# A change to a kernel

A Trainium2 kernel in Tile. Each change is traced through the code before it is run; then its result is given, and at the end why.

## The inputs

From the reference program:

~~~python
kernel_name = 'mk_conv_attn_hybrid_d2_conv_nchw256_9d83c4'
~~~

The reference program's inputs, by name, type and shape:

~~~text
x: float32 [4, 256, 32, 32]
L0_conv_norm_w: float32 [256]
L0_conv_norm_b: float32 [256]
L0_conv_skip_scale: float32 [1]
L0_conv_m_inw: float32 [4, 256, 64]
L0_conv_m_convw: float32 [4, 128, 4]
L0_conv_m_convb: float32 [4, 128]
L0_conv_m_xpw: float32 [4, 36, 128]
L0_conv_m_dtw: float32 [4, 128, 4]
L0_conv_m_dtb: float32 [4, 128]
L0_conv_m_alog: float32 [4, 128, 16]
L0_conv_m_d: float32 [4, 128]
L0_conv_m_outw: float32 [4, 64, 128]
L0_conv_qdw_w: float32 [4, 64, 3]
L0_conv_qdw_b: float32 [4]
L0_conv_qpw_w: float32 [4, 4, 1]
L0_conv_qpw_b: float32 [4]
L0_conv_rdw_w: float32 [256, 1, 3]
L0_conv_rdw_b: float32 [256]
L0_conv_rpw_w: float32 [256, 256, 1]
L0_conv_rpw_b: float32 [256]
L0_conv_fdw_w: float32 [512, 1, 3]
L0_conv_fdw_b: float32 [512]
L0_conv_fpw_w: float32 [256, 512, 1]
L0_conv_fpw_b: float32 [256]
L0_conv_lc_w: float32 [256, 1, 3]
L0_conv_lc_b: float32 [256]
L0_conv_attn_inw: float32 [768, 256]
L0_conv_attn_inb: float32 [768]
L0_conv_attn_outw: float32 [256, 256]
L0_conv_attn_outb: float32 [256]
L0_conv_lgn_w: float32 [256]
L0_conv_lgn_b: float32 [256]
L0_conv_fc_w: float32 [256, 512]
L0_conv_fc_b: float32 [256]
L0_conv_dwc_w: float32 [256, 1, 3, 3]
L0_conv_dwc_b: float32 [256]
L0_conv_proj_w: float32 [256, 256]
L0_conv_proj_b: float32 [256]
L1_attn_Wq: float32 [256, 256]
L1_attn_bq: float32 [256]
L1_attn_Wk: float32 [256, 256]
L1_attn_bk: float32 [256]
L1_attn_Wv: float32 [256, 256]
L1_attn_bv: float32 [256]
L1_ffn_gate_w: float32 [256, 16]
L1_ffn_gate_b: float32 [16]
L1_ffn_w1: float32 [16, 256, 512]
L1_ffn_w2: float32 [16, 256, 512]
L1_ffn_w3: float32 [16, 512, 256]
~~~

## The kernel

This version passes the check below. Parts that the changes do not touch are left out, as marked.

~~~python
import contextlib
import numpy as np
import concourse.bacc as bacc
import concourse.bass as bass
import concourse.tile as tile
from concourse import mybir
from concourse.bass_utils import run_bass_kernel_spmd
F32 = mybir.dt.float32
BF16 = mybir.dt.bfloat16
AF = mybir.ActivationFunctionType
ALU = mybir.AluOpType
AX = mybir.AxisListType
PSUM = bass.MemoryType.PSUM
B, C, HH, WW = 4, 256, 32, 32
N = HH * WW
NP = N + 2
P = 128
CT = C // P
NT = N // P
NB, DM, DIN, DS, DTR, K = 4, 64, 128, 16, 4, 4
NH, HD = 8, 32
NE, HID = 16, 512
DB, XL = P // DS, K - 1
# ... lines 24 to 30 left out
EPS = 1e-5
QSCALE = 1.0 / HD**0.5
# ... lines 33 to 43 left out
def _pack(i):
# ... lines 45 to 49 left out
    def cols(a):
# ... lines 51 to 99 left out
    pick = np.zeros((3, 32 // DB, DB, 32 // DB, DS, DB), np.float32)
# ... lines 101 to 103 left out
    grp = np.kron(np.eye(16, dtype=np.float32), np.full((8, 8), 1.0 / (8 * N), np.float32))
# ... lines 105 to 120 left out
        self.keys = [("bank", id(self))]
        self.ops = []
class Plan:
    LATENCY = {"PE": 250, "DVE": 130, "ACT": 150, "POOL": 150, "SP": 100}
    def __init__(self):
        self.main, self.fill, self.low = {}, {}, {}
        self.writer, self.readers = {}, {}
        self.banks, self.position, self.count = [], -1, 0
        self.group, self.side = None, None
    def bank(self):
        bank = Bank()
        self.alive = getattr(self, "alive", [])
        self.alive.append(bank)
        return bank
    @contextlib.contextmanager
    def beside(self, first, last, low=False):
        self.group, self.side = [], self.low if low else self.fill
        yield
        for i, op in enumerate(self.group):
            op["at"] = first + (last - first) * i / len(self.group)
        self.group = None
    def add(self, engine, ns, emit, reads=(), writes=(), bank=None, take=False, give=False, pos=None, lag=0):
        reads, writes = list(reads), list(writes)
        banks = bank if isinstance(bank, list) else [] if bank is None else [bank]
        for bank in banks:
            (reads if give or engine != "PE" else writes).extend(bank.keys)
        deps = []
        for k in reads:
            if k in self.writer:
                deps.append(self.writer[k])
        for k in writes:
            deps.extend(self.readers.get(k, ()))
            if k in self.writer:
                deps.append(self.writer[k])
        op = dict(
            engine=engine, ns=ns, emit=emit, deps=deps, banks=banks, take=take, give=give, pos=pos, lag=lag,
            end=None, at=None, n=self.count,
        )
        self.count += 1
        for bank in banks:
            bank.ops.append(op)
        for k in reads:
            self.readers.setdefault(k, []).append(op)
        for k in writes:
            self.writer[k], self.readers[k] = op, []
        if self.group is None:
            self.main.setdefault(engine, []).append(op)
        else:
            self.group.append(op)
            self.side.setdefault(engine, []).append(op)
        return op
    def run(self):
        time = dict.fromkeys(self.LATENCY, 0.0)
        free = [0.0] * len(self.banks)
        taken = {"main": 0, "fill": 0, "low": 0}
        kinds = {"main": self.main, "fill": self.fill, "low": self.low}
# ... lines 177 to 180 left out
        def start(op, kind):
# ... lines 182 to 186 left out
            if op["take"]:
                n = len(op["banks"])
                open_ = sorted(f for f in free if f is not None)
                most = 3 if kind == "main" else 2 if kind == "fill" or not self.main.get("PE") else 1
# ... lines 191 to 193 left out
                todo, seen = [o for bank in op["banks"] for o in bank.ops], {op["n"]}
# ... lines 195 to 212 left out
        while left:
            choices = []
            for e in time:
                m = best(self.main.get(e, ()), "main", 6, lambda op: True)
                f = best(self.fill.get(e, ()), "fill", 40, lambda op: op["at"] <= self.position)
                low = best(self.low.get(e, ()), "low", 40, lambda op: op["at"] <= self.position)
                if m is None or f is None:
                    pick, kind = (f, "fill") if m is None else (m, "main")
                else:
                    late = self.position - f[1]["at"]
                    if e == "PE":
# ... lines 224 to 226 left out
                    else:
                        is_main = True
                    pick, kind = (m, "main") if is_main else (f, "fill")
                if low is not None and (pick is None or low[0] + (0 if e == "DVE" and kind == "fill" else low[1]["ns"]) <= pick[0] + 100):
                    pick, kind = low, "low"
                if pick is not None:
                    choices.append((pick[0], pick[1]["n"], e, kind, pick[1]))
            if not choices:
                nxt = [op["at"] for k in ("fill", "low") for ops in kinds[k].values() for op in ops if op["at"] > self.position]
                assert nxt, "the plan has a circle"
                self.position = min(nxt)
                continue
            t, _, e, kind, op = min(choices, key=lambda c: c[:2])
            for bank in op["banks"] if op["take"] else ():
                i = min((f, i) for i, f in enumerate(free) if f is not None)[1]
                free[i] = None
                bank.t, bank.i, bank.kind = self.banks[i], i, kind
                taken[kind] += 1
            op["emit"]()
            op["end"] = t + op["ns"] + op["lag"]
            time[e] = t + op["ns"]
            for bank in op["banks"] if op["give"] else ():
                free[bank.i] = op["end"] + self.LATENCY[e]
                taken[bank.kind] -= 1
            if op["pos"] is not None:
                self.position = max(self.position, op["pos"])
            kinds[kind][e].remove(op)
            left -= 1
        self.time = time
def body(tc, g, out):
    nc = tc.nc
    act, mm = nc.scalar.activation, nc.tensor.matmul
    ts, tt, stt = nc.vector.tensor_scalar, nc.vector.tensor_tensor, nc.vector.scalar_tensor_tensor
    HALVES = (slice(0, 512), slice(512, 1024))
    def pool(name, bufs, **kw):
        return tc.tile_pool(name=name, bufs=bufs, **kw)
    with pool("const", 1) as cp, pool("dram", 1, space=bass.MemoryType.DRAM) as drp, contextlib.ExitStack() as late:
        def load(name, shape, src=None, where=None):
            t = (where or cp).tile(shape, F32, tag=name, name=name)
            nc.sync.dma_start(out=t, in_=g[name] if src is None else src)
            return t
        cst = load("const", [P, 7 * P - DB + NE + TT + NTILE + 1])
        ident, grp, avg = cst[:, 0:P], cst[:, P : 2 * P], cst[:, 2 * P : 3 * P]
        c0 = 3 * P
        iota = cst[:, c0 : c0 + NE]
        before, ones = cst[:, c0 + NE : c0 + NE + P], cst[:, c0 + NE + P : c0 + NE + 2 * P]
        c0 += NE + 2 * P
        tok2, itile, ipart = cst[:, c0 : c0 + TT], cst[:, c0 + TT : c0 + TT + NTILE], cst[:, c0 + TT + NTILE : c0 + TT + NTILE + 1]
        strip = cst[:, c0 + TT + NTILE + 1 :]
        vec = load("vec", [P, VCOLS])
        def V(name, j=0, n=1):
            return vec[:, VOFF[name] + j : VOFF[name] + j + n]
        eps = cp.tile([P, 1], F32, tag="eps", name="eps")
# ... lines 280 to 318 stand in the diff
            t = xmp.tile([P, CT, XL + N + 1], F32, tag=f"xm{b}", name=f"xm{b}")
            nc.gpsimd.memset(t[:, :, 0:XL], 0.0)
            nc.gpsimd.memset(t[:, :, XL + N :], 0.0)
            XM.append(t)
        NJ = DIN // DB
        order = [(nb, b) for b in range(B) for nb in range(NB)]
        NBLK = NJ * len(order)
        with pool("mconst", 1) as mc, pool("front", 1) as fp, pool("dts", 2, space=bass.MemoryType.DRAM) as dsp, pool(
            "mps", 1, space=PSUM
        ) as mps:
            m_cu = mc.tile([P, CT, K, DIN], F32, tag="m_cu", name="m_cu")
            m_wdt = mc.tile([P, NB, DIN], F32, tag="m_wdt", name="m_wdt")
            pick = mc.tile([96, 32 // DB, P], BF16, tag="pick", name="pick")
            aneg = mc.tile([P, NB * DS], F32, tag="aneg", name="aneg")
            def block(nb, b):
                q0 = (nb % 2) * DM
                return slice(q0, q0 + DM), XM[b][q0 : q0 + DM, nb // 2]
            def big():
                return mps.tile([P, N], F32, tag="mm", name="mm")
            def front(n):
                nb, b = order[n]
                rows_in, xb = block(nb, b)
                r = state[n] = {}
                def project(part):
                    if part == 0:
                        r["pu"] = big()
                    h = HALVES[part // 2]
                    for k in range(part % 2 * 2, part % 2 * 2 + 2):
                        mm(r["pu"][:, h], m_cu[rows_in, nb // 2, k], xb[:, k + h.start : k + h.stop], start=k == 0, stop=k == K - 1)
                def silu():
                    r["u"] = fp.tile([P, N], F32, tag="u", name="u", bufs=3)
                    act(r["u"], r["pu"], AF.Silu, bias=V("convb", nb), scale=1.0)
                def project_dt():
                    r["pdt"] = big()
                    for h in HALVES:
                        mm(r["pdt"][:, h], m_wdt[:, nb, :], r["u"][:, h], start=True, stop=True)
                def exps():
                    e = r["e"] = fp.tile([P, N], F32, tag="e", name="e")
                    dt = r["dt"] = fp.tile([P, N], F32, tag="dt", name="dt")
                    act(e, r["pdt"], AF.Abs, bias=V("dtb", nb), scale=1.0)
                    act(dt, r["pdt"], AF.Relu, bias=V("dtb", nb), scale=1.0)
                    act(e, e, AF.Exp, scale=-1.0)
                    act(r["pdt"], e, AF.Identity, bias=one, scale=1.0)
                def rest():
                    stt(r["e"], r["pdt"], -1.0, r["e"], ALU.add, ALU.subtract)
                def log():
                    act(r["pdt"], r["pdt"], AF.Ln)
                    nc.gpsimd.tensor_tensor(r["dt"], r["dt"], r["e"], ALU.subtract)
                def dt_out():
                    tt(r["dt"], r["dt"], r["pdt"], ALU.add)
                    r["ds"] = dsp.tile([NJ, DB, N], F32, tag="ds", name="ds")
                    nc.sync.dma_start(out=r["ds"].rearrange("j d n -> (j d) n"), in_=r["dt"])
                def times_u():
                    nc.gpsimd.tensor_tensor(r["e"], r["dt"], r["u"], ALU.mult)
                def part1():
                    p = r["parts"] = fp.tile([P, 3, N], BF16, tag="parts", name="parts")
                    nc.scalar.copy(p[:, 0], r["e"])
                    nc.gpsimd.tensor_tensor(r["e"], r["e"], p[:, 0], ALU.subtract)
                def part2():
                    p = r["parts"]
                    nc.scalar.copy(p[:, 1], r["e"])
                    nc.gpsimd.tensor_tensor(p[:, 2], r["e"], p[:, 1], ALU.subtract)
                def turn():
                    dq = dsp.tile([P, 3, N], BF16, tag="dq", name="dq")
                    nc.sync.dma_start(out=dq, in_=r["parts"])
                    U = r["U"] = fp.tile([96, 4, N], BF16, tag="U", name="U", bufs=2)
                    for q in range(3):
                        nc.sync.dma_start(out=U[32 * q : 32 * q + 32], in_=dq.rearrange("(t c) q n -> q c t n", c=32)[q])
                def spread(c):
                    p = big()
                    for h in HALVES:
                        mm(p[:, h], m_bc[:, nb, c * P : (c + 1) * P], r["u"][:, h], start=True, stop=True)
                    t = r["BC"[c]] = fp.tile([P, N], F32, tag=f"bc{c}", name=f"bc{c}", bufs=2)
                    nc.scalar.copy(t, p)
                return [(i - 5, lambda i=i: project(i)) for i in range(4)] + [
                    (-1, silu), (0, project_dt), (1, exps), (3, rest), (4, log), (5, dt_out), (6, times_u),
                    (8, part1), (8, lambda: spread(0)), (9, lambda: spread(1)), (10, part2), (11, turn),
                ]
            def gate(n):
                nb, b = order[n]
                rows_in, xb = block(nb, b)
                p = big()
                for h in HALVES:
                    mm(p[:, h], m_in[rows_in, nb // 2, DIN:], xb[:, XL + h.start : XL + h.stop], start=True, stop=True)
                state[n]["sz"] = fp.tile([P, N], F32, tag="sz", name="sz")
                act(state[n]["sz"], p, AF.Silu)
            def gated(n):
                nb, b = order[n]
                u = state[n]["u"]
                stt(u, u, V("dd", nb), state[n]["pY"], ALU.mult, ALU.add)
                nc.gpsimd.tensor_tensor(u, u, state[n]["sz"], ALU.mult)
            def project_out(n):
                nb, b = order[n]
                rows_out, xb = block(nb, b)
                po = state[n]["po"] = big()
                for h in HALVES:
                    mm(po[rows_out, h], m_out[:, nb, :], state[n]["u"][:, h], start=True, stop=True)
            def store(n):
                nb, b = order[n]
                rows_out, xb = block(nb, b)
# ... lines 419 to 476 stand in the diff
            fpw = load("fpw", [P, 2 * CT, C])
            inw = load("inw", [P, CT, 3 * C])
            outw = load("outw", [P, CT, C])
            fcw = load("fcw", [P, 2 * CT, C])
            projw = load("projw", [P, CT, C])
            wq, wk, wv = (load(n, [P, CT, C]) for n in ("wq", "wk", "wv"))
            gw = load("gw", [P, CT, NE])
            rows = load("rows", [P, 2 * C + NE], g["rows"].partition_broadcast(P))
            with pool("scan", 4) as sp, pool("yps", 1, space=PSUM) as yps, pool("dps", 2, space=PSUM) as dps:
                dAs, dBus, hss = {}, {}, {}
                def fetch(t):
                    if t < NBLK:
                        dAs[t] = sp.tile([P, N], F32, tag="dA", name="dA", bufs=5)
                        nc.sync.dma_start(out=dAs[t], in_=state[t // NJ]["ds"][t % NJ].unsqueeze(0).to_broadcast([DS, DB, N]))
                def decay(t):
                    if t < NBLK:
                        c = order[t // NJ][0] * NJ + t % NJ
                        act(dAs[t], dAs[t], AF.Exp, scale=aneg[:, c : c + 1])
                def select(t):
                    if t < NBLK:
                        j = t % NJ
                        dBus[t] = dps.tile([P, N], F32, tag="dBu", name="dBu")
                        for h in HALVES:
                            mm(dBus[t][:, h], pick[:, j % 4], state[t // NJ]["U"][:, j // 4, h], start=True, stop=True)
                def add_up(t):
                    if 0 <= t < NBLK:
                        r, j, hs = state[t // NJ], t % NJ, hss.pop(t)
                        if j == 0:
                            r["pY"] = yps.tile([P, N], F32, tag="y", name="pY")
                        for h in HALVES:
                            mm(r["pY"][:, h], strip[:, P - DB - j * DB : 2 * P - DB - j * DB], hs[:, h], start=j == 0, stop=j == NJ - 1)
                with tc.manual_schedule():
                    for t in range(4):
                        fetch(t)
                    for t in range(3):
                        decay(t)
                    for t in range(2):
                        select(t)
                    for t in range(NBLK + 9):
                        n, j = t // NJ, t % NJ
                        if t < NBLK:
                            r = state[n]
                            dBu = dBus.pop(t)
                            tt(dBu, dBu, r["B"], ALU.mult)
                            hs = hss[t] = sp.tile([P, N], F32, tag="hs", name="hs")
                            nc.vector.tensor_tensor_scan(hs, dAs.pop(t), dBu, 0.0, ALU.mult, ALU.add)
                            nc.gpsimd.tensor_tensor(hs, hs, r["C"], ALU.mult)
                        if j == 2 and n > 0:
                            gated(n - 1)
                        select(t + 2)
                        add_up(t - 2)
                        fetch(t + 4)
                        decay(t + 3)
                        for ahead in (1, 2):
                            if n + ahead < len(order):
                                for i, step in fronts[n + ahead]:
                                    if i == j - (ahead - 1) * NJ:
                                        step()
# ... lines 535 to 538 left out
                        if n < len(order) and j == 10:
                            gate(n)
        X = [t[:, :, XL : XL + N] for t in XM]
        plan = Plan()
# ... lines 543 to 547 left out
        with pool("sets", 1) as wp, pool("work", 1) as kp, pool("ps2", 1, space=PSUM) as ps:
            sets, wbufs = [], []
            for s in range(2):
                both = [wp.tile([P, 2 * CT * n], F32, tag=f"b{s}{j}", name=f"b{s}{j}") for j, n in enumerate((N, NP))]
                bufs = [t.rearrange("p (j k n) -> p j k n", j=2, k=CT)[:, j] for t in both for j in range(2)]
# ... lines 553 to 555 left out
                for t in bufs[2:]:
                    nc.gpsimd.memset(t[:, :, 0:1], 0.0)
                    nc.gpsimd.memset(t[:, :, NP - 1 : NP], 0.0)
                sets.append(bufs)
            XI = (HH + 2) * (WW + 2)
            misc = kp.tile([P, N + XI + NP], F32, tag="misc", name="misc")
            rstd, q12 = misc[:, :N], misc[:96, N + XI :]
            xi = misc[:, N : N + XI].rearrange("p (a b) -> p a b", a=HH + 2)
            nc.gpsimd.memset(misc[:, N:], 0.0)
            wbufs.append(misc[:, : 2 * CT * HID + HID // P * C])
# ... lines 566 to 572 left out
            S = [ps.tile([P, N], F32, tag=f"s{i}", name=f"s{i}") for i in range(2)]
            plan.banks = [ps.tile([P, 512], F32, tag=f"k{i}", name=f"k{i}") for i in range(4)]
# ... lines 575 to 577 left out
            def BK(b, j, ks=range(CT), hs=range(2)):
                return [(b % 2, j, k, h) for k in ks for h in hs]
            def keys_of(b, j):
                return lambda ks=range(CT), hs=range(2): BK(b, j, ks, hs)
            def KX(b, ks=range(CT), hs=range(2)):
                return [("x", b, k, h) for k in ks for h in hs]
            add = plan.add
            def taps(b, dst, dkeys, src, skeys, wname, bname, k):
                add("DVE", 810, lambda: ts(dst, src[:, 1 : 1 + N], V(wname, 3 * k + 1), V(bname, k), ALU.mult, ALU.add), skeys, dkeys)
                for o in (0, 2):
                    add(
                        "DVE", 1270, lambda o=o: stt(dst, src[:, o : o + N], V(wname, 3 * k + o), dst, ALU.mult, ALU.add),
                        skeys + dkeys, dkeys,
                    )
            def matmuls(bank, w, m, parts, h, keys):
                for i in range(0, len(parts), 2):
                    def emit(i=i):
                        for k in (i, i + 1):
                            mm(bank.t, w[:, k, m * P : (m + 1) * P], parts[k][:, HALVES[h]], start=k == 0, stop=k == len(parts) - 1)
                    add("PE", 1720, emit, keys[i] + keys[i + 1], (), bank, take=i == 0)
            def prepare():
                bank = plan.bank()
                def bias():
                    for m in range(CT):
                        for k in range(CT):
                            mm(bank.t[:, m : m + 1], fcw[:, CT + k, m * P : (m + 1) * P], V("outb", k), start=k == 0, stop=k == CT - 1)
                add("PE", 600, bias, ["fcw"], (), bank, take=True)
                add("DVE", 150, lambda: tt(fcb, bank.t[:, 0:2], V("fc_b", 0, 2), ALU.add), (), ["fcb"], bank, give=True)
                banks = [plan.bank() for _ in range(CT)]
                def fold():
                    for i in range(CT):
                        for k in range(CT):
                            mm(banks[i].t[:, 0:C], outw[:, k, i * P : (i + 1) * P], fcw[:, CT + k, :], start=k == 0, stop=k == CT - 1)
                add("PE", 1800, fold, ["fcw"], (), banks, take=True)
                for i in range(CT):
                    add("DVE", 400, lambda i=i: nc.vector.tensor_copy(fcw[:, CT + i, :], banks[i].t[:, 0:C]), (), ["fcw"], banks[i], give=True)
                def centre():
                    nc.vector.tensor_reduce(wmean, fcw, AX.X, ALU.add)
                    ts(wmean, wmean, 1.0 / C, None, ALU.mult)
                    tt(fcw, fcw, wmean.unsqueeze(2).to_broadcast([P, 2 * CT, C]), ALU.subtract)
                add("DVE", 2600, centre, ["fcw"], ["fcw"])
                mean = plan.bank()
                add("PE", 300, lambda: mm(mean.t[:, 0:2], avg, fcb, start=True, stop=True), ["fcb"], (), mean, take=True)
                def centre_bias():
                    for m in range(CT):
                        tt(fcb, fcb, mean.t[:, m : m + 1].to_broadcast([P, CT]), ALU.subtract)
                add("DVE", 300, centre_bias, ["fcb"], ["fcb"], mean, give=True)
                pb = plan.bank()
                def proj_bias():
                    for m in range(CT):
                        for k in range(CT):
                            mm(pb.t[:, m : m + 1], projw[:, k, m * P : (m + 1) * P], V("norm_b", k), start=k == 0, stop=k == CT - 1)
# ... lines 630 to 633 left out
            def ahead_of(b):
# ... lines 635 to 641 left out
                for h in range(2):
# ... lines 643 to 647 left out
                    def shifted(h=h, bank=bank):
                        for j in range(3):
                            rows_j, c0 = slice(32 * j, 32 * j + NB), HALVES[h].start + 2 - j
                            act(
                                q12[rows_j, c0 : c0 + 512], bank.t[rows_j], AF.Identity,
                                bias=V("qdw_b")[rows_j] if j == 1 else 0.0, scale=1.0,
# ... lines 654 to 669 left out
                    add("POOL", 2350, lambda k=k: nc.gpsimd.tensor_tensor(X[b][:, k], X[b][:, k], buf[1][:, k], ALU.mult), BK(b, 1, [k]), KX(b, [k]))
# ... lines 671 to 681 left out
                xs, xm2 = mid(b, 3), mid(b, 2)
# ... lines 683 to 692 left out
                parts = mid(b, 1) + mid(b, 0)
# ... lines 694 to 701 left out
                for m in range(2 * CT):
                    for h in range(2):
# ... lines 704 to 706 left out
                        add(
                            "ACT", 580, lambda m=m, h=h, j=j, k=k, bank=bank: act(
                                mid(b, j)[k][:, HALVES[h]], bank.t, AF.Identity,
                                bias=inbq[:, m : m + 1] if m < CT else V("inb", m), scale=QSCALE if m < CT else 1.0,
# ... lines 711 to 728 left out
            def attention(n):
                per = 2 * CT * NT
                def where(n):
# ... lines 732 to 745 left out
                            "DVE", 1220, lambda i=i, u=u: nc.vector.tensor_reduce(nms[u], S[i], AX.X, ALU.max, negate=True),
# ... lines 747 to 754 left out
                def turn(i):
                    b, qt, k, two = where(n - 1)
                    u, m = (2 * (n - 1) + i) % 4, (n - 1) // 2 % 2
                    for half in range(2):
# ... lines 759 to 764 left out
                        dst = pTs[m][half][:, 2 * two + i]
                        on_act = half == 0 or (i == 1 and n % 2 == 0)
                        add(
                            "ACT" if on_act else "DVE", 580 if on_act else 690,
                            lambda dst=dst, bank=bank, on_act=on_act: (nc.scalar.copy if on_act else nc.vector.tensor_copy)(dst, bank.t),
                            (), [("pT", m, half, two, i)], bank, give=True,
                        )
                def weigh():
# ... lines 773 to 785 left out
                    dst = mid(b, 2)[k][:, qt * P : (qt + 1) * P]
                    keys = BK(b, 2, [k], [qt // 4])
# ... lines 788 to 797 left out
            def normalised(parts, keys, sq, sqkeys, r, rkey, groups, last=False):
                for hs in groups:
                    cols = slice(HALVES[hs[0]].start, HALVES[hs[-1]].stop)
# ... lines 801 to 803 left out
                    banks = {h: plan.bank() for h in hs}
                    def var(hs=hs, banks=banks):
                        for h in hs:
                            for k in range(CT):
                                mm(banks[h].t, avg, sq[k][:, HALVES[h]], start=k == 0, stop=k == CT - 1)
                    add("PE", 1720 * n, var, sqkeys(hs=hs), (), list(banks.values()), take=True)
                    def first(hs=hs, cols=cols, banks=banks):
                        for h in hs:
                            act(r[:, HALVES[h]], banks[h].t, AF.Ln, bias=eps, scale=1.0)
                        act(r[:, cols], r[:, cols], AF.Exp, scale=-0.5)
                    add("ACT", 2600 + 1150 * n, first, [k for x in banks.values() for k in x.keys], [rkey])
                    tmp = sq[0]
# ... lines 816 to 828 left out
            def after_of(b):
# ... lines 830 to 846 left out
                parts = [X[b][:, k] for k in range(CT)] + oT
                for h in range(2):
                    for m in range(CT):
                        bank = plan.bank()
                        keys = [KX(b, [k], [h]) + ["fcw"] for k in range(CT)] + [BK(b, 2, [k], [h]) for k in range(CT)]
# ... lines 852 to 878 left out
                for k in range(CT):
# ... lines 880 to 885 left out
                    for j in range(9):
                        def conv(k=k, j=j):
                            d3 = xd[k].rearrange("p (h w) -> p h w", h=HH)
                            src = xi[:, j // 3 : j // 3 + HH, j % 3 : j % 3 + WW]
# ... lines 890 to 895 left out
                for h in range(2):
                    bank = plan.bank()
                    def mean(h=h, bank=bank):
                        for k in range(CT):
                            mm(bank.t, avg, xd[k][:, HALVES[h]], start=k == 0, stop=k == CT - 1)
# ... lines 901 to 937 left out
            def centred(src, skeys, dst, dkeys, hs):
                for h in hs:
                    bank = plan.bank()
                    def mean(h=h, bank=bank):
                        for k in range(CT):
                            mm(bank.t, avg, src[k][:, HALVES[h]], start=k == 0, stop=k == CT - 1)
# ... lines 944 to 949 left out
            def v_of(b):
                t, keys = homes[b]["v"]
                return (lambda j: t[j // HT][:, j % HT * C : (j % HT + 1) * C]), (lambda j: keys([j // HT]))
            def l1_before(b):
# ... lines 954 to 957 left out
                for what, w, bias in (("q", wq, "bq"), ("k", wk, "bk")):
                    dst, dk = home[what]
# ... lines 960 to 968 left out
                for u in range(NT // 2):
# ... lines 970 to 976 left out
                    dst = homes[b]["v"][0][u // 2][:, u % 2 * 2 * C : (u % 2 + 1) * 2 * C].rearrange("p (t c) -> p t c", c=C)
# ... lines 978 to 982 left out
            def l1_attention(i):
# ... lines 984 to 992 left out
                        "DVE", 1220, lambda: nc.vector.tensor_reduce(nms[i % 8], S[i % 2], AX.X, ALU.max, negate=True),
# ... lines 994 to 999 left out
                if 0 <= i - 1 < B * NT:
                    u = (i - 1) % 2
                    for half in range(2):
# ... lines 1003 to 1008 left out
                        dst = pTs[0][0][:, 2 * u + half]
# ... lines 1010 to 1037 left out
            def l1_after(b, half):
# ... lines 1039 to 1086 left out
                def weights():
                    tt(sm, m1, m2, ALU.add)
                    nc.vector.reciprocal(sm, sm)
                    for c, m in enumerate((m1, m2)):
                        ts(pairs[:, c, :, 0], tok2[:, bt], 0.5, None, ALU.mult)
                        tt(pairs[:, c, :, 1], m, sm, ALU.mult)
# ... lines 1093 to 1135 left out
            NM = EROWS // TS
# ... lines 1137 to 1142 left out
            def tile_tables(is_early):
# ... lines 1144 to 1146 left out
                cols = kp.tile([P, 6, NE], F32, tag=f"cols{tag}", name=f"cols{tag}")
# ... lines 1148 to 1150 left out
                cnt, ntl, end, first, full, left = (cols[:, j] for j in range(6))
# ... lines 1152 to 1304 left out
                        "DVE", 420, lambda xT=xT, px=px: nc.vector.tensor_copy(xT, px.t[:, 0 : CT * TS].rearrange("p (k t) -> p k t", k=CT)),
# ... lines 1306 to 1429 left out
~~~

## The check

Each version is built for the chip and then run in the instruction-level simulator with its race detector on. The run must end, and the outputs must be finite and agree with the reference within bounds. A version can fail by a data race, a semaphore race, a deadlock, NaN or inf, wrong values, a read of memory that it has not written, or a refusal by the build. The simulator fills memory that was never written with NaN and refuses most reads of bytes that still belong to an earlier tile. Tile gives a tile its slot at its first write; tiles of one tag take their slots in the order in which the code first writes them, while other ready work may be reordered; a deadlock over slots is found when the kernel is built.

## Change 1, to the kernel above

~~~diff
--- before.py
+++ after.py
@@ -280,39 +280,11 @@
         nc.vector.memset(eps, EPS)
         one = cp.tile([P, 1], F32, tag="one", name="one")
         nc.vector.memset(one, 1.0)
-        def rsqrt(r, var, tmp):
-            act(r, var, AF.Ln, bias=eps, scale=1.0)
-            act(r, r, AF.Exp, scale=-0.5)
-            stt(tmp, r, -0.5, r, ALU.mult, ALU.mult)
-            stt(tmp, var, EPS, tmp, ALU.add, ALU.mult)
-            stt(r, tmp, 1.5, r, ALU.add, ALU.mult)
-        def layernorm(wp, ps, src, dst, tag="cm", bufs=None):
-            pm = ps.tile([P, N], F32, tag="big", name="pm")
-            for h in HALVES:
-                for k in range(CT):
-                    mm(pm[:, h], avg, src[k][:, h], start=k == 0, stop=k == CT - 1)
-            xc = wp.tile([P, CT, N], F32, tag=tag, name="xc", bufs=bufs)
-            sq = wp.tile([P, CT, N], F32, tag=tag, name="sq", bufs=bufs)
-            for k in range(CT):
-                tt(xc[:, k], src[k], pm, ALU.subtract)
-                act(sq[:, k], xc[:, k], AF.Square)
-            pv = ps.tile([P, N], F32, tag="big", name="pv")
-            for h in HALVES:
-                for k in range(CT):
-                    mm(pv[:, h], avg, sq[:, k, h], start=k == 0, stop=k == CT - 1)
-            r = wp.tile([P, N], F32, tag="rstd", name="r", bufs=1)
-            rsqrt(r, pv, sq[:, 0])
-            for k in range(CT):
-                nc.gpsimd.tensor_tensor(dst[k], xc[:, k], r, ALU.mult)
         table = drp.tile([NE * EROWS, 2], F32, tag="table", name="table")
         tokens = drp.tile([B * N, C], F32, tag="tokens", name="tokens")
         acc = drp.tile([B * N + P, C], F32, tag="acc", name="acc")
         gst = cp.tile([P, 6, B * CT], F32, tag="gst", name="gst")
         sums, nmean, ssq, grstd, gtmp, gvar = (gst[:, j] for j in range(6))
-        def groupnorm(dst, x, b):
-            for k in range(CT):
-                j = b * CT + k
-                ts(dst[k], x[:, k], nmean[:, j : j + 1], grstd[:, j : j + 1], ALU.add, ALU.mult)
         xmp = late.enter_context(pool("xm", 1))
         XM = []
         for b in range(B):
@@ -419,58 +391,193 @@
                 xb = xb[:, XL : XL + N]
                 stt(xb, xb, V("skip")[rows_out], state[n]["po"][rows_out], ALU.mult, ALU.add)
             state = {}
-            with pool("lnA", 1) as wp, pool("lnAps", 2, space=PSUM) as ps:
-                def load_x(b):
-                    t = wp.tile([P, CT, N], F32, tag="xs", name="xs", bufs=3)
-                    nc.sync.dma_start(out=t, in_=g["x"][b].rearrange("(t p) n -> p t n", p=P))
-                    return t
-                xs = [load_x(0)]
+            with pool("lnA", 1) as wp, pool("lnAps", 1, space=PSUM) as ps:
+                pre = Plan()
+                pre.banks = [ps.tile([P, 512], F32, tag=f"k{i}", name=f"k{i}") for i in range(5)]
+                add = pre.add
+                pg = ps.tile([P, B, 2, CT], F32, tag="pg", name="pg")
+                xs = [wp.tile([P, CT, N], F32, tag=f"xs{b}", name=f"xs{b}") for b in range(B)]
+                sqs = [wp.tile([P, CT, N], F32, tag=f"sq{i}", name=f"sq{i}") for i in range(2)]
+                roots = [wp.tile([P, N], F32, tag=f"r{i}", name=f"r{i}") for i in range(2)]
+                for k in range(CT):
+                    nc.sync.dma_start(out=xs[0][:, k], in_=g["x"][0, k * P : (k + 1) * P])
                 m_in = load("m_in", [P, CT, 2 * DIN], where=mc)
-                convr = wp.tile([P, CT, K, DIN], F32, tag="xc", name="convr", bufs=3)
-                nc.sync.dma_start(out=convr[:, :, :, :], in_=g["convr"])
+                convr = sqs[1][:, 0].rearrange("p (k c n) -> p k c n", k=CT, c=K)
+                nc.sync.dma_start(out=convr, in_=g["convr"])
                 m_xp = load("m_xp", [DTR, NB, DIN], where=mc)
                 m_dt = load("m_dt", [DTR, NB, DIN], where=mc)
-                m_bc = load("m_bc", [P, NB, 2 * P], where=mc)
                 pickf = wp.tile([96, 32 // DB, P], F32, tag="pickf", name="pickf")
                 nc.sync.dma_start(out=pickf, in_=g["pick"].rearrange("k (j p) -> k j p", j=32 // DB))
+                m_bc = load("m_bc", [P, NB, 2 * P], where=mc)
+                for b in range(1, B):
+                    nc.sync.dma_start(out=xs[b], in_=g["x"][b].rearrange("(t p) n -> p t n", p=P))
                 m_out = load("m_out", [P, NB, DM], where=mc)
+                def XS(b, ks=range(CT), hs=range(2)):
+                    return [("xs", b, k, h) for k in ks for h in hs]
+                def SQ(b, ks=range(CT), hs=range(2)):
+                    return [("sq", b % 2, k, h) for k in ks for h in hs]
+                def XN(b, ks=range(CT), hs=range(2)):
+                    return [("xn", b, k, h) for k in ks for h in hs]
+                def small_root(r, v, tmp):
+                    ts(v, v, EPS, None, ALU.add)
+                    nc.vector.tensor_copy(r, v.bitcast(mybir.dt.int32))
+                    ts(tmp.bitcast(mybir.dt.int32), r, -0.5, float(0x5F3759DF), ALU.mult, ALU.add)
+                    for i in range(4):
+                        a, c = (tmp, r) if i % 2 == 0 else (r, tmp)
+                        stt(c, a, -0.5, a, ALU.mult, ALU.mult)
+                        stt(c, v, 1.0, c, ALU.mult, ALU.mult)
+                        stt(c, c, 1.5, a, ALU.add, ALU.mult)
+                    nc.vector.tensor_copy(r, tmp) if False else None
                 def normalise(b):
-                    x, cols = xs[b], slice(b * CT, (b + 1) * CT)
-                    nc.vector.tensor_reduce(sums[:, cols], x, AX.X, ALU.add)
-                    pg = ps.tile([P, 2, CT], F32, tag="pg", name="pg", bufs=1)
-                    mm(pg[:, 0], grp, sums[:, cols], start=True, stop=True)
-                    ts(nmean[:, cols], pg[:, 0], -1.0, None, ALU.mult)
+                    x, sq, r = xs[b], sqs[b % 2], roots[b % 2]
+                    cols = slice(b * CT, (b + 1) * CT)
+                    mine = [("gn", b)]
                     for k in range(CT):
                         j = b * CT + k
-                        junk = wp.tile([P, N], F32, tag="junk", name="junk")
-                        act(junk, x[:, k], AF.Square, bias=nmean[:, j : j + 1], scale=1.0, accum_out=ssq[:, j : j + 1])
-                    mm(pg[:, 1], grp, ssq[:, cols], start=True, stop=True)
-                    nc.vector.tensor_copy(gvar[:, cols], pg[:, 1])
-                    rsqrt(grstd[:, cols], gvar[:, cols], gtmp[:, cols])
-                    both_k = [x[:, k] for k in range(CT)]
-                    groupnorm(both_k, x, b)
+                        add("DVE", 1170, lambda k=k, j=j: nc.vector.tensor_reduce(sums[:, j : j + 1], x[:, k], AX.X, ALU.add), XS(b, [k]), [("sum", b, k)])
+                    add("PE", 350, lambda: mm(pg[:, b, 0], grp, sums[:, cols], start=True, stop=True), [("sum", b, k) for k in range(CT)], mine)
+                    add("DVE", 160, lambda: ts(nmean[:, cols], pg[:, b, 0], -1.0, None, ALU.mult), mine, mine)
+                    for k in range(CT):
+                        j = b * CT + k
+                        add(
+                            "ACT", 1350, lambda k=k, j=j: act(sq[:, k], x[:, k], AF.Square, bias=nmean[:, j : j + 1], scale=1.0, accum_out=ssq[:, j : j + 1]),
+                            mine + XS(b, [k]), SQ(b, [k]) + [("ssq", b, k)],
+                        )
+                    add("PE", 350, lambda: mm(pg[:, b, 1], grp, ssq[:, cols], start=True, stop=True), [("ssq", b, k) for k in range(CT)], mine)
+                    def scale():
+                        nc.vector.tensor_copy(gvar[:, cols], pg[:, b, 1])
+                        small_root(grstd[:, cols], gvar[:, cols], gtmp[:, cols])
+                    add("DVE", 2600, scale, mine, mine)
+                    for k in range(CT):
+                        j = b * CT + k
+                        add(
+                            "DVE", 820, lambda k=k, j=j: ts(x[:, k], x[:, k], nmean[:, j : j + 1], grstd[:, j : j + 1], ALU.add, ALU.mult),
+                            mine + XS(b, [k]), XS(b, [k]),
+                        )
+                    for h in range(2):
+                        bank = pre.bank()
+                        def mean(h=h, bank=bank):
+                            for k in range(CT):
+                                mm(bank.t, avg, x[:, k, HALVES[h]], start=k == 0, stop=k == CT - 1)
+                        add("PE", 1720, mean, XS(b, hs=[h]), (), bank, take=True)
+                        for k in range(CT):
+                            add(
+                                "DVE", 690, lambda k=k, h=h, bank=bank: tt(x[:, k, HALVES[h]], x[:, k, HALVES[h]], bank.t, ALU.subtract),
+                                XS(b, [k], [h]), XS(b, [k], [h]), bank, give=k == CT - 1,
+                            )
+                    for h in range(2):
+                        for k in range(CT):
+                            add("ACT", 580, lambda k=k, h=h: act(sq[:, k, HALVES[h]], x[:, k, HALVES[h]], AF.Square), XS(b, [k], [h]), SQ(b, [k], [h]))
+                    banks = [pre.bank() for h in range(2)]
+                    def var():
+                        for h in range(2):
+                            for k in range(CT):
+                                mm(banks[h].t, avg, sq[:, k, HALVES[h]], start=k == 0, stop=k == CT - 1)
+                    add("PE", 3440, var, SQ(b), (), banks, take=True)
+                    def first():
+                        for h in range(2):
+                            act(r[:, HALVES[h]], banks[h].t, AF.Ln, bias=eps, scale=1.0)
+                        act(r, r, AF.Exp, scale=-0.5)
+                    add("ACT", 4900, first, [k for x in banks for k in x.keys], [("r", b % 2)])
+                    add("DVE", 1270, lambda: stt(sq[:, 0], r, -0.5, r, ALU.mult, ALU.mult), [("r", b % 2)], SQ(b, [0]))
+                    for h in range(2):
+                        add(
+                            "DVE", 690, lambda h=h: stt(sq[:, 0, HALVES[h]], banks[h].t, EPS, sq[:, 0, HALVES[h]], ALU.add, ALU.mult),
+                            SQ(b, [0], [h]), SQ(b, [0], [h]), banks[h], give=True,
+                        )
+                    add("DVE", 1270, lambda: stt(r, sq[:, 0], 1.5, r, ALU.add, ALU.mult), [("r", b % 2)] + SQ(b, [0]), [("r", b % 2)])
                     dst = [XM[b][:, k, XL : XL + N] for k in range(CT)]
-                    layernorm(wp, ps, both_k, dst, tag="xc", bufs=3)
                     for k in range(CT):
-                        act(dst[k], dst[k], AF.Identity, bias=V("norm_b", k), scale=V("norm_w", k))
-                tt(m_cu, m_in[:, :, 0:DIN].unsqueeze(2).to_broadcast([P, CT, K, DIN]), convr, ALU.mult)
-                pw = big()
-                for nb in range(NB):
-                    mm(pw[:, nb * DIN : (nb + 1) * DIN], m_xp[:, nb], m_dt[:, nb], start=True, stop=True)
-                nc.vector.tensor_copy(m_wdt, pw[:, 0 : NB * DIN].rearrange("p (n d) -> p n d", n=NB))
-                nc.vector.tensor_copy(pick, pickf)
-                act(aneg, V("alog", 0, NB * DS), AF.Exp)
-                ts(aneg, aneg, -1.0, None, ALU.mult)
+                        if b == 0 and k == 0:
+                            for h in range(2):
+                                add(
+                                    "DVE", 640, lambda h=h: tt(dst[0][:, HALVES[h]], x[:, 0, HALVES[h]], r[:, HALVES[h]], ALU.mult),
+                                    XS(b, [0], [h]) + [("r", 0)], XN(b, [0], [h]),
+                                )
+                                add(
+                                    "ACT", 580, lambda h=h: act(dst[0][:, HALVES[h]], dst[0][:, HALVES[h]], AF.Identity, bias=V("norm_b", 0), scale=V("norm_w", 0)),
+                                    XN(b, [0], [h]), XN(b, [0], [h]),
+                                )
+                            continue
+                        add("POOL", 2350, lambda k=k: nc.gpsimd.tensor_tensor(dst[k], x[:, k], r, ALU.mult), XS(b, [k]) + [("r", b % 2)], XN(b, [k]))
+                        add(
+                            "ACT", 1150, lambda k=k: act(dst[k], dst[k], AF.Identity, bias=V("norm_b", k), scale=V("norm_w", k)),
+                            XN(b, [k]), XN(b, [k]),
+                        )
+                def weights():
+                    def taps():
+                        tt(m_cu, m_in[:, :, 0:DIN].unsqueeze(2).to_broadcast([P, CT, K, DIN]), convr, ALU.mult)
+                    add("DVE", 1270, taps, SQ(1, [0]), ["m_cu"] + SQ(1, [0]))
+                    bank = pre.bank()
+                    def low_rank():
+                        for nb in range(NB):
+                            mm(bank.t[:, nb * DIN : (nb + 1) * DIN], m_xp[:, nb], m_dt[:, nb], start=True, stop=True)
+                    add("PE", 2000, low_rank, (), (), bank, take=True)
+                    add("DVE", 690, lambda: nc.vector.tensor_copy(m_wdt, bank.t.rearrange("p (n d) -> p n d", n=NB)), (), ["m_wdt"], bank, give=True)
+                    add("DVE", 420, lambda: nc.vector.tensor_copy(pick, pickf), (), ["pick"])
+                    add("ACT", 1540, lambda: act(aneg, V("alog", 0, NB * DS), AF.Exp), (), ["aneg"])
+                    add("DVE", 200, lambda: ts(aneg, aneg, -1.0, None, ALU.mult), ["aneg"], ["aneg"])
+                def first_front():
+                    r = state[0] = {}
+                    rows_in, xb = block(0, 0)
+                    for name, bufs, tag in (("u", 3, "u"), ("e", 1, "e"), ("dt", 1, "dt"), ("B", 2, "bc0"), ("C", 2, "bc1")):
+                        r[name] = fp.tile([P, N], F32, tag=tag, name=tag, bufs=bufs)
+                    p = r["parts"] = fp.tile([P, 3, N], BF16, tag="parts", name="parts")
+                    U = r["U"] = fp.tile([96, 4, N], BF16, tag="U", name="U", bufs=2)
+                    r["ds"] = dsp.tile([NJ, DB, N], F32, tag="ds", name="ds")
+                    dq = dsp.tile([P, 3, N], BF16, tag="dq", name="dq")
+                    u, e, dt = r["u"], r["e"], r["dt"]
+                    for h, H in enumerate(HALVES):
+                        bank = pre.bank()
+                        for part in range(2):
+                            def project(part=part, H=H, bank=bank):
+                                for k in (2 * part, 2 * part + 1):
+                                    mm(bank.t, m_cu[rows_in, 0, k], xb[:, k + H.start : k + H.stop], start=k == 0, stop=k == K - 1)
+                            add("PE", 1720, project, XN(0, [0], range(h + 1)) + ["m_cu"], (), bank, take=part == 0)
+                        add("ACT", 580 + 1280 * (h == 0), lambda H=H, bank=bank: act(u[:, H], bank.t, AF.Silu, bias=V("convb", 0), scale=1.0), (), [("u", h)], bank, give=True)
+                    pd = [pre.bank() for h in range(2)]
+                    for h, H in enumerate(HALVES):
+                        add("PE", 860, lambda h=h, H=H: mm(pd[h].t, m_wdt[:, 0, :], u[:, H], start=True, stop=True), [("u", h), "m_wdt"], (), pd[h], take=True)
+                    for h, H in enumerate(HALVES):
+                        add("ACT", 570, lambda h=h, H=H: act(e[:, H], pd[h].t, AF.Abs, bias=V("dtb", 0), scale=1.0), pd[h].keys, [("e", h)])
+                        add("ACT", 570, lambda h=h, H=H: act(dt[:, H], pd[h].t, AF.Relu, bias=V("dtb", 0), scale=1.0), pd[h].keys, [("dt", h)])
+                    for h, H in enumerate(HALVES):
+                        add("ACT", 570 + 1280 * (h == 0), lambda h=h, H=H: act(e[:, H], e[:, H], AF.Exp, scale=-1.0), [("e", h)], [("e", h)])
+                        add("DVE", 690, lambda h=h, H=H: ts(pd[h].t, e[:, H], 1.0, None, ALU.add), [("e", h)] + pd[h].keys, pd[h].keys)
+                        add("DVE", 690, lambda h=h, H=H: stt(e[:, H], pd[h].t, -1.0, e[:, H], ALU.add, ALU.subtract), pd[h].keys + [("e", h)], [("e", h)])
+                        add("POOL", 1180, lambda h=h, H=H: nc.gpsimd.tensor_tensor(dt[:, H], dt[:, H], e[:, H], ALU.subtract), [("e", h), ("dt", h)], [("dt", h)])
+                    for h, H in enumerate(HALVES):
+                        add("ACT", 580 + 1280 * (h == 0), lambda h=h: act(pd[h].t, pd[h].t, AF.Ln), pd[h].keys, pd[h].keys)
+                        add("DVE", 690, lambda h=h, H=H: tt(dt[:, H], dt[:, H], pd[h].t, ALU.add), [("dt", h)] + pd[h].keys, [("dt", h)], pd[h], give=True)
+                    add("SP", 900, lambda: nc.sync.dma_start(out=r["ds"].rearrange("j d n -> (j d) n"), in_=dt), [("dt", 0), ("dt", 1)], ["ds"], lag=2000)
+                    for h, H in enumerate(HALVES):
+                        add("DVE", 640, lambda H=H: tt(e[:, H], dt[:, H], u[:, H], ALU.mult), [("dt", h), ("u", h)], [("e", h)])
+                        add("ACT", 570, lambda H=H: nc.scalar.copy(p[:, 0, H], e[:, H]), [("e", h)], [("p", h)])
+                        add("DVE", 640, lambda H=H: tt(e[:, H], e[:, H], p[:, 0, H], ALU.subtract), [("e", h), ("p", h)], [("e", h)])
+                        add("ACT", 570, lambda H=H: nc.scalar.copy(p[:, 1, H], e[:, H]), [("e", h)], [("p", h)])
+                        add("DVE", 640, lambda H=H: tt(p[:, 2, H], e[:, H], p[:, 1, H], ALU.subtract), [("e", h), ("p", h)], [("p", h)])
+                    add("SP", 900, lambda: nc.sync.dma_start(out=dq, in_=p), [("p", 0), ("p", 1)], ["dq"], lag=2000)
+                    for q in range(3):
+                        add("SP", 900, lambda q=q: nc.sync.dma_start(out=U[32 * q : 32 * q + 32], in_=dq.rearrange("(t c) q n -> q c t n", c=32)[q]), ["dq"], [("U", q)], lag=2000)
+                    for c in range(2):
+                        for h, H in enumerate(HALVES):
+                            bank = pre.bank()
+                            add("PE", 860, lambda c=c, H=H, bank=bank: mm(bank.t, m_bc[:, 0, c * P : (c + 1) * P], u[:, H], start=True, stop=True), [("u", h)], (), bank, take=True)
+                            add("ACT", 580, lambda c=c, H=H, bank=bank: nc.scalar.copy(r["BC"[c]][:, H], bank.t), (), [("bc", c, h)], bank, give=True)
+                fronts = [front(n) for n in range(1, len(order))]
+                fronts = [None] + fronts
                 normalise(0)
-                fronts = [front(n) for n in range(len(order))]
-                for _, step in fronts[0]:
-                    step()
-                for i, step in fronts[1]:
-                    if i < 0:
-                        step()
-                for b in range(1, B):
-                    xs.append(load_x(b))
-                    normalise(b)
+                first_front()
+                with pre.beside(-1, -1):
+                    weights()
+                with pre.beside(-1, -1, low=True):
+                    for b in range(1, B):
+                        normalise(b)
+                    for i, step in fronts[1]:
+                        if i < 0:
+                            add("PE" if i < -1 else "ACT", 1720 if i < -1 else 1150, step, XN(0, [0]) + ["m_cu"], ["mm"])
+                with tc.manual_schedule():
+                    pre.run()
             qdw = load("qdw", [P, CT, 96])
             qpw = load("qpw", [96, C])
             rpw = load("rpw", [P, CT, C])
~~~

### Trace

1. The hunks in order.
 - Hunk 1 deletes the helpers `rsqrt`, `layernorm` and `groupnorm`.
 - Hunk 2, pools: `lnAps` goes from bufs 2 to bufs 1, with tags `k0`..`k4` and `pg`. `lnA` now holds `xs0..3`, `sq0/1`, `r0/1` and `pickf`.
 - Hunk 2, loads: x for batch 0 is loaded per k, `convr` becomes a view of `sqs[1][:, 0]`, and `m_bc` is loaded later.
 - Hunk 2, arithmetic: `small_root` replaces `rsqrt` for the group statistics.
 - Hunk 2, scheduling: `normalise`, `weights` and `first_front` become ops of a `Plan` named `pre`. The call order is `normalise(0)`, `first_front()`, `weights()` (fill), then batches 1..3 and the early steps of `fronts[1]` (low), then `pre.run()`.

2. Space. PSUM: `mps` holds one [P, 1024] fp32 tile, 4 KiB or 2 banks. The five `k` tiles take 5 banks, and `pg` is padded to 1. The sum is 8 of 8 banks, so it fits while `lnAps` is open. SBUF in `lnA`, new: 4·8 + 2·8 + 2·4 + 2 = 58 KiB. Old: `xs` 3·8 + `xc` 3·8 + `rstd` 4 + `junk` 4 + `pickf` 2 = 58 KiB. The sizes are equal.

3. The `convr` view. `sqs[1][:, 0]` has N = 1024 floats, and CT·K·DIN = 2·4·128 = 1024, so the shape fits. Could batch 1's `Square` overwrite it before `taps` reads it? `taps` reads and writes `SQ(1, [0])` and is added before `normalise(1)`, whose Square writes `("sq", 1, 0, h)`. The Square therefore depends on `taps`, and this closes.

4. `small_root`. After the int-to-float copy, `tmp` holds the magic-constant estimate. i=0 puts its result in `r`, i=1 in `tmp`, i=2 in `r`, i=3 in `tmp`. The copy back is disabled by `if False`. Does `r` then hold rubbish? i=3 has a = r and c = tmp, so it writes `tmp` only, and `r` keeps the result of three Newton steps. An initial error of about 3.4 % falls to roughly 2e-3, 5e-6, then fp32 rounding. The magic constant, rounded to fp32, moves by at most 64 units of the bit pattern, which is negligible. `grstd` is good.

5. `pg` is shared by four batches in one bank. Each matmul there has `start=True, stop=True`, so nothing accumulates across them. The Trainium skill's PSUM page says that `first_mm` clears bits and not data, so `pg[:, b, 0]` survives later matmuls. PE writes against DVE reads of the bank are accesses to one tile, which Tile serialises. This closes.

6. Dependencies inside `Plan.add`. For reads: `if k in self.writer: deps.append(self.writer[k])`. For writes: `deps.extend(self.readers.get(k, ()))`, plus the earlier writer. A dependency is thus taken only on ops added earlier, so the order of the `add` calls defines program order for each key.

7. Apply this to `m_cu`. `first_front()` runs before `weights()`. Its projections are added as `add("PE", 1720, project, XN(0, [0], range(h + 1)) + ["m_cu"], (), bank, take=part == 0)`. Does `"m_cu"` have a writer by then? `normalise(0)` writes only keys of the kinds sum, gn, sq, ssq, xs, r, xn and bank. No writer exists, so the read adds no dependency. The four projection ops (two halves, two parts) are recorded in `readers["m_cu"]`.

8. Next `weights()` adds `add("DVE", 1270, taps, SQ(1, [0]), ["m_cu"] + SQ(1, [0]))`. Its write of `"m_cu"` pulls in all four projections as dependencies. The plan now holds the reverse of the data flow: `taps`, the only writer of `m_cu`, must follow the matmuls that read it. Could fill priority rescue it, since `at` is -1 and `position` starts at -1? Eligibility by position does not remove deps. The body of `start` is left out, but if it honours deps, `taps` cannot be chosen until the projections have an `end`.

9. Is there a circle that would trip "the plan has a circle"? The projections depend on XN(0,[0]) and their bank. XN depends on batch 0's chain, which needs nothing from `weights`. `taps` depends on the projections. There is no circle, so the plan runs on and emits the first projection `mm(bank.t, m_cu[rows_in, 0, k], ...)` while no instruction has written `m_cu`. The tile is created by `m_cu = mc.tile(...)` before this block, and no DMA loads it: `m_in` and `convr` are loaded, and `m_cu` is only computed by `taps`.

10. `m_wdt` follows the same pattern. The `pd[h]` matmuls read `"m_wdt"` in `first_front`, and the copy that writes it is added later in `weights()`, with those matmuls as dependencies. It is a second read before a first write, met later than the first.

11. Can Tile's own tracking repair this? Tile derives dependencies from the order in which instructions are emitted. A read emitted before the write becomes a write-after-read, so the write waits for the read. A tile also receives its slot only at its first write, so at the projection `m_cu` has neither data nor a slot. Under `tc.manual_schedule()` the emitted order is the plan's order.

12. Remaining places, briefly. `pick` and `aneg` are written in `weights` and, outside `weights`, read only by the scan loop, after `pre.run()`. The early steps of `fronts[1]` are added after `taps` and so depend on it. `state[0]` gets every key that the scan and `gated(0)` use: u, B, C, U, ds. Helper uses of the deleted names in left-out lines cannot be checked.

13. Weighing. The inverted order on `m_cu` follows from the printed `add` and the printed call order, and does not depend on timing while deps are honoured. The forecast is a matmul that reads a tile never written, refused as such; if it were let through, NaN would follow. A complaint from the builder about a tile without a slot is the less likely label.

Verdict before the run: it reads memory that it has not written, or goes out of bounds (chance of passing: 4 in 100).

### Result

The version read memory that it had not written, or went out of bounds.

~~~text
RuntimeError: Attempt to read data for sbuf tensor m_cu_98 (id: 15) accessed memory that's uninitialized
~~~

## Trying a fix

Steps 7 to 9 found this: `m_cu_98` (id 15) is the `m_cu` that the `project` matmuls read before `taps` writes it. Step 10 has the same slip on `m_wdt`. Adding `weights()` before `first_front()` gives both reads a writer and needs no change to `Plan.add`.

~~~diff
--- before.py
+++ after.py
@@ -568,7 +568,7 @@
                 fronts = [None] + fronts
                 normalise(0)
-                first_front()
                 with pre.beside(-1, -1):
                     weights()
+                first_front()
                 with pre.beside(-1, -1, low=True):
                     for b in range(1, B):
~~~

With the writers registered first, `project` depends on `taps`, and the `pd[h]` matmuls depend on the copy into `m_wdt`. Neither writer needs anything from `first_front()`, so no circle arises, and `taps` still precedes batch 1's Square. Tiles and space totals stay the same. The new risk is that the left-out selection and bank rules now meet main ops waiting on fill ops, or that a later fault was hidden. Both look less likely than a pass. Chance of passing: 87 in 100.

The patched version passed the check.

The run confirms that the reordered registration passes the simulator's check; the patched version was not run on a chip. The patch cures the fault: `taps` and the `m_wdt` copy are now registered before their readers. It gives up no part of the change, since `weights()` stays in the fill lane and may still run beside batch 0's chain. The run did not test the `m_wdt` order alone. No other place needs mending.

## Why change 1 failed

The deciding rule stands in the code of `Plan.add`: a read takes a dependency only `if k in self.writer`, that is, only on an op added earlier. Before the change, the code emitted the `tt` into `m_cu` and the `tensor_copy` into `m_wdt` ahead of the steps of `fronts[0]`, so plain program order put both writes before their reads.

A chip would be harmed (not run): by the code the projections precede the only write of `m_cu`, so they would multiply by leftover SBUF bytes.

The trace in hindsight. The forecast made before the first run was right. Steps 6 to 8 decided it, and they hold.

Step 12's list of keys is short: `gated(0)` also uses `pY` and `sz`, which `add_up` and `gate` set later, so nothing is missing there.

Step 8 rested on the left-out body of `start`, with its "if it honours deps"; both results fit that. The doubt in steps 11 and 13 about a tile without a slot is settled: the build raised no complaint, and the run reported an uninitialized read. Step 10's second fault, `m_wdt`, is the same inversion, and the message does not reach it; the patched version lacks it, because `weights()` now comes before `first_front()`.

To carry over. When ops are registered in a hand-written planner that finds dependencies from the order of its `add` calls, check for each key that the op which writes a value is added before the ops that need that value; a fill lane or an early `at` does not repair a reversed registration.
